# A change to a kernel

A Trainium2 kernel in raw Bass. Each change is traced through the code before it is run; then its result is given, and at the end why.

## The inputs

From the reference program:

~~~python
kernel_name = 'mk_conv_preact_d2_conv_nchw512_r4_cc65c7'
~~~

The reference program's inputs, by name, type and shape:

~~~text
x: float32 [32, 128, 16, 16]
L0_conv_grid1: float32 [128, 12]
L0_conv_base_w1: float32 [16, 128]
L0_conv_spline_w1: float32 [16, 128, 8]
L0_conv_scaler1: float32 [16, 128]
L0_conv_grid2: float32 [16, 12]
L0_conv_base_w2: float32 [128, 16]
L0_conv_spline_w2: float32 [128, 16, 8]
L0_conv_scaler2: float32 [128, 16]
L1_conv_w_pw1: float32 [256, 128]
L1_conv_w_pw2: float32 [128, 256]
L1_conv_star_scale: float32 [1]
L1_conv_star_bias: float32 [1]
L1_conv_rw_fc1_w: float32 [64, 128, 1, 1]
L1_conv_rw_fc1_b: float32 [64]
L1_conv_rw_conv_w: float32 [64, 64, 1, 1]
L1_conv_rw_conv_b: float32 [64]
L1_conv_rw_fc2_w: float32 [1024, 64, 1, 1]
L1_conv_rw_fc2_b: float32 [1024]
L1_conv_sp_fc1_w: float32 [64, 128, 3, 3]
L1_conv_sp_fc1_b: float32 [64]
L1_conv_sp_fc2_w: float32 [1024, 64, 3, 3]
L1_conv_sp_fc2_b: float32 [1024]
L1_conv_complex_weights: float32 [16, 9, 4, 2]
L1_conv_spatial_weights: float32 [16, 16, 4]
~~~

## The kernel

This version passes the check below. Parts that the changes do not touch are left out, as marked.

~~~python
from contextlib import ExitStack
import numpy as np
import concourse.bass as bass
from concourse import mybir
F32 = mybir.dt.float32
F16 = mybir.dt.float16
BF16 = mybir.dt.bfloat16
I32 = mybir.dt.int32
ALU = mybir.AluOpType
ACT = mybir.ActivationFunctionType
AX = mybir.AxisListType.X
P = 128
NB = 32
C = 128
SIDE = 16
HW = SIDE * SIDE
MED = 2 * C
NF = 4
HID = 64
TAPS = 9
PAD = SIDE + 2
KH = 16
KNOTS = 12
ORDER = 3
NK = KNOTS - 1 - ORDER
GROUP = 4
EPS = 1e-5
FMAX = 3.4028235e38
IT = 4
NIT = NB // IT
PAIRS = 5
GROUPS = 6
LEFT_PART = [0, 0, 0, 1, 1, 2]
RIGHT_PART = [0, 1, 2, 0, 1, 0]
X_CHUNKS = 8
HALF = NB // 2
def pair_tap(p):
    return min(2 * p, TAPS - 2)
def slots():
    inner = range(1, SIDE // 2)
    half = SIDE // 2
    found = [((0, 0), (0, half)), ((half, 0), (half, half))]
    for first in (0, 1):
        for ky in range(first, SIDE, 2):
            found += [((ky, kx), (ky, kx)) for kx in inner]
        for ky in range(first, half, 2):
            if ky:
                found += [((ky, kx), (ky, kx)) for kx in (0, half)]
    assert len(found) == P
    return found
# ... lines 51 to 79 left out
    def __init__(self, eng, sem):
        self.eng, self.sem, self.base, self.n = eng, sem, 0, 0
    def did(self, ins):
        ins.then_inc(self.sem, 1)
        self.n += 1
    def settle(self):
        self.eng.wait_ge(self.sem, self.base + self.n)
    def then(self, ins):
        self.did(ins)
        self.settle()
    def enter(self, start, i, per):
        self.base, self.n = start + i * per, 0
    def leave(self, start, rounds, per):
        assert self.n == per, self.n
        self.base, self.n = start + rounds * per, 0
EARLY = {"ident": P, "group": P, "grid1": KNOTS, "spline1": NK * KH, "base1": KH, "scaler1": KH}
KAN2 = {"grid2": KNOTS, "spline2": NK * C, "base2": C, "scaler2": C}
LATER = {"conv": TAPS * HID, "rw1": HID, "pw1": MED, "rwc": P, "pw2": MED, "logit_bias": 16, "hidden_bias": 3,
         "star": 2, "forward": 4 * 64, "inverse": 2 * P, "pixel_filters": 2 * NF}
SYM = {"sym": 4 * 2 * P, "filters": 2 * 2 * NF}
def columns(pack, name):
    lo = sum(list(pack.values())[:list(pack).index(name)])
    return slice(lo, lo + pack[name])
def build(nc, x, early, kan2, later, sym, branch_r, branch_s, out):
    ctx = ExitStack()
    with ctx:
        def sb(name, shape, dt=F32):
            return ctx.enter_context(nc.sbuf_tensor(name, shape, dt))
        def ps(name, shape, dt=F32):
            return ctx.enter_context(nc.psum_tensor(name, shape, dt))
        def sem(name):
            return ctx.enter_context(nc.semaphore(name))
# ... lines 112 to 117 left out
        def of(tensor, pack, name):
            return tensor[:, columns(pack, name)]
# ... lines 120 to 175 left out
        r2_pair = sb("r2_pair", [P, 2])
        r2_sum = sb("r2_sum", [P, NIT, 2])
        rows = sb("rows", [P, 3, 2, SIDE])
        win = sb("win", [P, 3, 3, NIT, 2])
        win_p = sb("win_p", [P, PAIRS, NB])
        r2_p = sb("r2_p", [HID, NB])
# ... lines 182 to 208 left out
        scaled, split_hi, split_lo = sem("scaled"), sem("split_hi"), sem("split_lo")
        filt_done, filt_copied, filt_cols, filt_ready = (sem(n) for n in ("filt_done", "filt_copied", "filt_cols", "filt_ready"))
        dist_ready, rel_ready, gm_in, gm_out, var_ready, std_ready, kan_in, kan_sig, kan_rhs, kan_done, coef_ready = (
            [sem(f"{name}{half}") for half in range(2)] for name in (
                "dist_ready", "rel_ready", "gm_in", "gm_out", "var_ready", "std_ready", "kan_in", "kan_sig",
                "kan_rhs", "kan_done", "coef_ready"))
        tables_set = sem("tables_set")
        x1_ready, logits_read = sem("x1_ready"), sem("logits_read")
        zh_ready, zl_ready, z_kept = sem("zh_ready"), sem("zl_ready"), sem("z_kept")
        rw1_done, conv_done, rwc_done = sem("rw1_done"), sem("conv_done"), sem("rwc_done")
        r1_ready, s1_ready, r2_ready = sem("r1_ready"), sem("s1_ready"), sem("r2_ready")
        r2_kept, win_ready = sem("r2_kept"), sem("win_ready")
        sums_ready, logits_done, copied, turned, soft_in, soft_exp = (sem(n) for n in (
# ... lines 222 to 231 left out
        def one(ap, n):
            if isinstance(n, int):
                return ap[:, n]
            return ap[:, bass.ds(n, 1)].squeeze(1)
        def half_of(half):
            return slice(half * HALF, (half + 1) * HALF)
# ... lines 238 to 243 left out
            def load(n):
                sp.dma_start(x_all[:, n * k:(n + 1) * k, :],
                             x[n * k:(n + 1) * k].rearrange("b c h w -> c b (h w)")).then_inc(in_x[n], 16)
# ... lines 247 to 260 left out
        def _(pool):
# ... lines 262 to 283 left out
            def places(half, layer):
                n = (C, KH)[layer]
                images = half_of(half)
                pool.wait_ge(inv_ready, 2)
                pool.wait_ge(dist_ready[half], layer + 1)
                for k in range(1, ORDER + 1):
                    m = KNOTS - k
                    pool.tensor_tensor(k_rel[0:n, k - 1, 0:m, images], k_dist[0:n, 0:m, images],
                                       k_inv[0:n, layer, k - 1, 0:m].unsqueeze(2).broadcast_to([n, m, HALF]), ALU.mult).then_inc(rel_ready[half], 1)
# ... lines 293 to 297 left out
            def residual(it):
                pool.wait_ge(zl_ready, it + 1)
                images = slice(it * IT, it * IT + IT) if isinstance(it, int) else bass.ds(it * IT, IT)
                for n, op in enumerate((ALU.mult, ALU.add)):
                    pool.tensor_tensor(x_all[:, images, :], x_all[:, images, :],
                                       coef[:, n, images].unsqueeze(2).broadcast_to([P, IT, HW]), op).then_inc(x1_ready, 1)
                    if n == 0:
                        pool.wait_ge(x1_ready, 2 * it + 1)
            residual(0)
            places(1, 1)
            pool.memset(rt_cols[:, :, :, :], 0.0).then_inc(zeroed, 1)
            with pool.Fori(1, NIT) as it:
                residual(it)
            def products(i):
                pool.wait_ge(terms_ready, 3 * i + 3)
                if not isinstance(i, int) or i >= 1:
                    pool.wait_ge(y_done, i)
                halved = [t[:, :, :, :].rearrange("p m a (o s) -> p m a o s", o=2) for t in (t_re, t_im)]
                pool.tensor_tensor(prod[:, :, :, 0, :], halved[0][:, :, 0], halved[1][:, :, 1], ALU.subtract).then_inc(prod_ready, 1)
                pool.tensor_tensor(prod[:, :, :, 1, :], halved[0][:, :, 1], halved[1][:, :, 0], ALU.add).then_inc(prod_ready, 1)
            def unfold(i):
                pool.wait_ge(folded_ready, i + 1)
                if not isinstance(i, int) or i >= 1:
                    pool.wait_ge(fin_ready, i)
                pool.tensor_tensor(waves[:, 0, :], folded[:, 0, :], folded[:, 1, :], ALU.add).then_inc(waves_ready, 1)
                pool.tensor_tensor(waves[:, 1, :], folded[:, 0, :], folded[:, 1, :], ALU.subtract).then_inc(waves_ready, 1)
                pool.wait_ge(waves_ready, 2 * i + 2)
                pool.wait_ge(sp_added, i + 1)
                pool.tensor_tensor(one(x_all, i), one(x_all, i), waves[:, :, :].rearrange("p u s -> p (u s)"), ALU.add).then_inc(fin_ready, 1)
# ... lines 327 to 334 left out
        def _(act):
# ... lines 336 to 342 left out
            def deviation(half, n):
                act.wait_ge(const_set, 1)
                act.wait_ge(var_ready[half], n)
                act.activation(small[:, 0, half_of(half)], gm_var[half], ACT.Sqrt, bias=eps[:, 0:1]).then_inc(std_ready[half], 1)
            def sigmoid_sum(half, layer):
                n, sums = ((KH, kan_hid), (C, kan_out))[layer]
                act.wait_ge(kan_done[half], layer + 1)
                act.activation(k_in[0:n, 1, half_of(half)], sums[half][0:n, :], ACT.Sigmoid).then_inc(kan_sig[half], 1)
            def sigmoid_in(half, layer):
                n = (C, KH)[layer]
                act.wait_ge(kan_in[half], layer + 1)
                act.activation(k_in[0:n, 1, half_of(half)], k_in[0:n, 0, half_of(half)], ACT.Sigmoid).then_inc(kan_sig[half], 1)
# ... lines 355 to 363 left out
            act.wait_ge(filt_done, 2)
            act.activation(filters[:, :], bank[4].bitcast(BF16)[:, 0:512], ACT.Identity).then_inc(filt_ready, 1)
            sigmoid_sum(0, 1)
            deviation(0, 2)
            def z_high(it, u):
                if not isinstance(it, int) or it >= 2:
                    act.wait_ge(conv_done, it - 1)
                    act.wait_ge(rw1_done, it - 1)
                    act.wait_ge(z_kept, 2 * it - 2)
                for k in range(IT):
                    b = it * IT + k
                    act.activation(zpad[u][:, 0, k, 1:SIDE + 1, 1:SIDE + 1],
                                   one(x_all, b).rearrange("p (h w) -> p h w", w=SIDE), ACT.Identity,
                                   bias=one(coef[:, 3, :].unsqueeze(2), b),
                                   scale=one(coef[:, 2, :].unsqueeze(2), b)).then_inc(zh_ready, 1)
            def hidden(it, u):
                act.wait_ge(rw1_done, it + 1)
                if not isinstance(it, int) or it >= 1:
                    act.wait_ge(rwc_done, it)
                act.activation(r1[:, :], bank[2 + u], ACT.Relu, bias=bias_col[:, 1:2], scale=w_max[:, 1:2]).then_inc(r1_ready, 1)
                act.wait_ge(conv_done, it + 1)
                if not isinstance(it, int) or it >= 1:
                    act.wait_ge(win_ready, it)
                    act.wait_ge(r2_kept, it)
                act.activation(s1[:, :, :, :].rearrange("p j h w -> p (j h w)"), bank[u], ACT.Relu,
                               bias=bias_col[:, 0:1], scale=w_max[:, 0:1]).then_inc(s1_ready, 1)
                act.wait_ge(rwc_done, it + 1)
                if not isinstance(it, int) or it >= 1:
                    act.wait_ge(r2_ready, 2 * it)
                for j in range(2):
                    act.activation(r2[:, j, :], bank[5 + u][:, j * HW:(j + 1) * HW], ACT.Relu,
                                   bias=bias_col[:, 2:3], accum_out=r2_pair[:, j:j + 1]).then_inc(r2_ready, 1)
            act.wait_ge(zeroed, 2)
            act.wait_ge(coef_ready[0], 1)
            z_high(0, 0)
            deviation(1, 1)
            sigmoid_in(1, 0)
            z_high(1, 1)
            sigmoid_sum(1, 0)
            hidden(0, 0)
            sigmoid_in(1, 1)
            z_high(2, 0)
            sigmoid_sum(1, 1)
            hidden(1, 1)
            deviation(1, 2)
            act.activation(scratch[:, :], eps[:, 0:1], ACT.Exp).then_inc(tables_set, 1)
            act.wait_ge(coef_ready[1], 1)
            with act.Fori(1, 3) as j:
                z_high(2 * j + 1, 1)
                hidden(2 * j, 0)
                z_high(2 * j + 2, 0)
                hidden(2 * j + 1, 1)
            def logits_copy(half):
                act.wait_ge(logits_done, half + 1)
                if half:
                    act.wait_ge(turned, 1)
                act.activation(by_image[:, :, :].rearrange("p s m -> p (s m)"), bank[7 - half], ACT.Identity).then_inc(copied, 1)
            def exponentials(half):
                act.wait_ge(soft_in, half + 1)
                act.activation(logit, logit, ACT.Exp).then_inc(soft_exp, 1)
            def repeated_parts(half):
                for g in range(GROUPS):
                    part = LEFT_PART[g]
                    if g != LEFT_PART.index(part):
                        act.wait_ge(rt_ready, 3 * half + part + 1)
                        act.activation(rt_cols[:, half * HALF:(half + 1) * HALF, :, g * 8:g * 8 + 8].rearrange("p b m c -> p c m b"),
                                       rt_part[part][:, :, :].rearrange("p (c m) b -> p c m b", m=2), ACT.Identity).then_inc(rt_dup, 1)
            def relu_square(i):
                act.wait_ge(v_done, i + 1)
                if not isinstance(i, int) or i >= 1:
                    act.wait_ge(sq_ready, i)
                act.activation(relu_v[:, :], bank[0], ACT.Relu, scale=w_max[:, 2:3]).then_inc(relu_ready, 1)
                act.wait_ge(relu_ready, i + 1)
                if not isinstance(i, int) or i >= 1:
                    act.wait_ge(xp_ready, i)
                act.activation(sq_v[:, :], relu_v[:, :], ACT.Square).then_inc(sq_ready, 1)
            def spectrum(i):
                act.wait_ge(dft_done, i + 1)
                if not isinstance(i, int) or i >= 1:
                    act.wait_ge(terms_ready, 3 * i)
                act.activation(spec[:, :, :, :].rearrange("p m a s -> p (m a s)"), bank[2], ACT.Identity).then_inc(spec_ready, 1)
            def spatial_mix(i):
                act.wait_ge(w_done, i + 1)
                if not isinstance(i, int) or i >= 1:
                    act.wait_ge(qt_ready, i)
                act.activation(swt[:, :, :], mixed_pixel, ACT.Identity).then_inc(sw_ready, 1)
            def route_copy(i):
                act.wait_ge(rt_done, i + 1)
                if not isinstance(i, int) or i >= 1:
                    act.wait_ge(w_done, i)
                act.activation(route[:, :, :], bank[7][:, 0:2 * P].rearrange("p (m c) -> p m c", m=2), ACT.Identity).then_inc(rt_out, 1)
            def y_copy(i):
                act.wait_ge(y_done, i + 1)
                if not isinstance(i, int) or i >= 1:
                    act.wait_ge(folded_done, i)
                act.activation(y_sb[:, :, :].rearrange("p a d -> p (a d)"), bank[1][:, 0:2 * C], ACT.Identity).then_inc(y_ready, 1)
            def folded_copy(i):
                act.wait_ge(folded_done, i + 1)
                if not isinstance(i, int) or i >= 1:
                    act.wait_ge(waves_ready, 2 * i)
                act.activation(folded[:, :, :].rearrange("p u s -> p (u s)"), bank[7][:, 2 * P:], ACT.Identity).then_inc(folded_ready, 1)
            logits_copy(0)
            z_high(7, 1)
            hidden(6, 0)
            relu_square(0)
            exponentials(0)
            spectrum(0)
            relu_square(1)
            hidden(7, 1)
            repeated_parts(0)
            route_copy(0)
            spatial_mix(0)
            spectrum(1)
            relu_square(2)
            logits_copy(1)
            route_copy(1)
            spatial_mix(1)
            y_copy(0)
            route_copy(2)
            exponentials(1)
            folded_copy(0)
            def round_of(i):
                relu_square(i + 2)
                spectrum(i + 1)
                spatial_mix(i + 1)
                route_copy(i + 2)
                y_copy(i)
                folded_copy(i)
            repeated_parts(1)
            with act.Fori(1, NB - 2) as i:
                round_of(i)
            spectrum(NB - 1)
            spatial_mix(NB - 1)
            y_copy(NB - 2)
            folded_copy(NB - 2)
            y_copy(NB - 1)
            folded_copy(NB - 1)
        @block.vector
        def _(dve):
            steps = Steps(dve, dve_step)
            tt = dve.tensor_tensor
            dve.memset(eps[:, :], EPS).then_inc(const_set, 1)
            dve.memset(ones[:, :], 1.0).then_inc(const_set, 1)
            dve.wait_ge(in_early, 16)
            tt(kan1_t[:, 0:NK, :], kan1_t[:, 0:NK, :],
               scaler1_sb.unsqueeze(1).broadcast_to([C, NK, KH]), ALU.mult).then_inc(kan_w_ready, 1)
            dve.tensor_copy(ident_b[:, :], ident).then_inc(const_set, 1)
            def inverses(layer, n, grid):
                for k in range(1, ORDER + 1):
                    steps.did(tt(k_den[0:n, layer, k - 1, 0:KNOTS - k], grid[:, k:KNOTS], grid[:, 0:KNOTS - k], ALU.subtract))
                steps.settle()
                for k in range(1, ORDER + 1):
                    last = dve.reciprocal(k_inv[0:n, layer, k - 1, 0:KNOTS - k], k_den[0:n, layer, k - 1, 0:KNOTS - k])
                    if k < ORDER:
                        steps.did(last)
                last.then_inc(inv_ready, 1)
            inverses(0, C, grid1_sb)
            dve.wait_ge(in_kan2, 16)
            inverses(1, KH, grid2_sb)
            def statistics(n):
                dve.wait_ge(in_x[n], 16)
                for b in range(n * NB // X_CHUNKS, (n + 1) * NB // X_CHUNKS):
                    steps.did(dve.bn_stats(stats[:, b, :], x_all[:, b, :]))
            t0, t1, t2, t3, t4, t5 = (small[:, n, :] for n in range(1, 7))
            def channel_stats(half):
                images = half_of(half)
                m_e, m_o, v_e, v_o = (stats[:, images, n] for n in (1, 4, 2, 5))
                steps.settle()
                steps.did(tt(t0[:, images], m_e, m_o, ALU.add))
                steps.did(tt(t1[:, images], m_e, m_o, ALU.subtract))
                steps.did(tt(t2[:, images], v_e, v_o, ALU.add))
                steps.settle()
                dve.tensor_scalar(mean[:, images], t0[:, images], 0.5, None, ALU.mult).then_inc(gm_in[half], 1)
                steps.then(dve.scalar_tensor_tensor(out=t3[:, images], in0=t1[:, images], scalar=0.25, in1=t1[:, images],
                                                    op0=ALU.mult, op1=ALU.mult))
                steps.did(dve.scalar_tensor_tensor(out=var[:, images], in0=t2[:, images], scalar=1.0 / HW, in1=t3[:, images],
                                                   op0=ALU.mult, op1=ALU.add))
                dve.wait_ge(gm_in[half], 1)
            def group_spread(half, n):
                images = half_of(half)
                dve.wait_ge(gm_out[half], n)
                steps.did(dve.tensor_copy(g_mean[:, images], gm_mean[half]))
                steps.then(tt(t0[:, images], mean[:, images], gm_mean[half], ALU.subtract))
                steps.then(tt(t4[:, images], t0[:, images], t0[:, images], ALU.mult))
                tt(t5[:, images], t4[:, images], var[:, images], ALU.add).then_inc(gm_in[half], 1)
            def inverse_deviation(half, n):
                images = half_of(half)
                dve.wait_ge(std_ready[half], n)
                steps.then(dve.reciprocal(small[:, 7, images], small[:, 0, images]))
            def kan_input(half):
                images = half_of(half)
                inverse_deviation(half, 1)
                steps.then(tt(t1[:, images], t0[:, images], small[:, 7, images], ALU.mult))
                steps.did(tt(nan_mask[:, images], t1[:, images], t1[:, images], ALU.is_equal))
                steps.then(dve.memset(t2[:, images], 0.0))
                steps.then(dve.copy_predicated(t2[:, images], nan_mask[:, images], t1[:, images]))
                dve.tensor_scalar(k_in[:, 0, images], t2[:, images], FMAX, -FMAX, ALU.min, ALU.max).then_inc(kan_in[half], 1)
                dve.wait_ge(kan_in[half], 1)
            def kan_layer(half, layer):
                n, grid = ((C, grid1_sb), (KH, grid2_sb))[layer]
                images = half_of(half)
                s = k_in[0:n, 0, images].unsqueeze(1)
                full = [n, KNOTS, HALF]
                tt(k_dist[0:n, :, images], s.broadcast_to(full), grid.unsqueeze(2).broadcast_to(full), ALU.subtract).then_inc(dist_ready[half], 1)
                dve.wait_ge(dist_ready[half], layer + 1)
                steps.then(dve.tensor_scalar(k_ge[0:n, :, images], k_dist[0:n, :, images], 0.0, None, ALU.is_ge))
                steps.then(dve.scalar_tensor_tensor(out=k_bas[0:n, :, images], in0=k_dist[0:n, 1:KNOTS, images], scalar=0.0,
                                                    in1=k_ge[0:n, 0:KNOTS - 1, images], op0=ALU.is_lt, op1=ALU.mult))
                for k in range(1, ORDER + 1):
                    m = KNOTS - k
                    dve.wait_ge(rel_ready[half], ORDER * layer + k)
                    steps.then(tt(k_t[0:n, 0:m, images], k_rel[0:n, k - 1, 0:m, images], k_bas[0:n, 0:m, images], ALU.mult))
                    steps.then(tt(k_u[0:n, 0:m - 1, images], k_t[0:n, 0:m - 1, images], k_t[0:n, 1:m, images], ALU.subtract))
                    if k < ORDER:
# ... lines 578 to 582 left out
            def kan_hidden(half):
                images = half_of(half)
                dve.wait_ge(kan_sig[half], 2)
                tt(k_in[0:KH, 0, images], kan_hid[half][0:KH, :], k_in[0:KH, 1, images], ALU.mult).then_inc(kan_in[half], 1)
                dve.wait_ge(kan_in[half], 2)
# ... lines 588 to 600 left out
            def z_coefficients(half):
                images = half_of(half)
                ca, cb, cza, czb = (coef[:, n, images] for n in range(4))
                inverse_deviation(half, 2)
                steps.did(tt(cza, ca, small[:, 7, images], ALU.mult))
                steps.then(tt(t1[:, images], cb, g_mean[:, images], ALU.subtract))
                tt(czb, t1[:, images], small[:, 7, images], ALU.mult).then_inc(coef_ready[half], 1)
                dve.wait_ge(coef_ready[half], 1)
# ... lines 609 to 635 left out
            def z_low(it, u):
                base = it * IT
                for k in range(IT):
                    steps.did(dve.tensor_scalar(z32[:, k, :], one(x_all, base + k), one(cza.unsqueeze(2), base + k),
                                                one(czb.unsqueeze(2), base + k), ALU.mult, ALU.add))
                steps.settle()
                dve.wait_ge(zh_ready, base + IT)
                inner = zpad[u][:, :, :, 1:SIDE + 1, 1:SIDE + 1]
                z4 = z32[:, :, :].rearrange("p k (h w) -> p k h w", w=SIDE)
                tt(inner[:, 1], z4, inner[:, 0], ALU.subtract).then_inc(zl_ready, 1)
                dve.wait_ge(zl_ready, it + 1)
                kept = z_all[:, bass.ds(base, IT), :, :] if not isinstance(base, int) else z_all[:, base:base + IT, :, :]
                for part in range(2):
                    dve.tensor_copy(kept[:, :, part, :].rearrange("p k (h w) -> p k h w", w=SIDE),
                                    inner[:, part]).then_inc(z_kept, 1)
            def windows(it):
                dve.wait_ge(s1_ready, it + 1)
                flat = s1[:, :, :, :].rearrange("p j h w -> p (j h) w")
                mid = rows[:, 1, :, :].rearrange("p j h -> p (j h)")
                steps.then(dve.tensor_reduce(mid, flat, AX, ALU.add))
                steps.did(tt(rows[:, 0, :, :], rows[:, 1, :, :], s1[:, :, :, SIDE - 1], ALU.subtract))
                steps.then(tt(rows[:, 2, :, :], rows[:, 1, :, :], s1[:, :, :, 0], ALU.subtract))
                def at(ky):
                    w = win[:, ky]
                    return w[:, :, it, :] if isinstance(it, int) else w[:, :, bass.ds(it, 1), :].squeeze(2)
                steps.then(dve.tensor_reduce(at(1), rows[:, :, :, :], AX, ALU.add))
                steps.did(tt(at(0), at(1), rows[:, :, :, SIDE - 1], ALU.subtract))
                tt(at(2), at(1), rows[:, :, :, 0], ALU.subtract).then_inc(win_ready, 1)
                dve.wait_ge(win_ready, it + 1)
                steps.settle()
                dve.wait_ge(r2_ready, 2 * it + 2)
                dve.tensor_copy(one(r2_sum, it), r2_pair[:, :]).then_inc(r2_kept, 1)
            z_low(0, 0)
            kan_input(1)
            kan_layer(1, 0)
            z_low(1, 1)
            kan_hidden(1)
            kan_layer(1, 1)
            windows(0)
            image_coefficients(1)
            z_low(2, 0)
            group_spread(1, 2)
            z_coefficients(1)
            start = steps.base + steps.n
            per = 2 * (IT + 5)
            with dve.Fori(1, 3) as j:
                steps.enter(start - per, j, per)
                windows(2 * j - 1)
                z_low(2 * j + 1, 1)
                windows(2 * j)
                z_low(2 * j + 2, 0)
            steps.leave(start, 2, per)
            def image_sums(half):
                dve.wait_ge(zeroed, 4)
                if half:
                    dve.wait_ge(logits_done, 1)
                its = slice(half * NIT // 2, (half + 1) * NIT // 2)
                dve.wait_ge(r2_kept, its.stop)
                win_b = win_p[:, :, :].rearrange("p q (n g j) -> p q n g j", g=2, j=2)[:, :, its]
                taps = win[:, :, :, :, :].rearrange("p a b n j -> p (a b) n j")[:, :, its]
                r2_b = r2_p[:, :].rearrange("p (n g j) -> p n g j", g=2, j=2)[:, its]
                for g in range(2):
                    rows_g = slice(HID * g, HID * g + HID)
                    for u in range(2):
                        rows_u = slice(HID * u, HID * u + HID)
                        dve.tensor_scalar(win_b[rows_u, 0:4, :, g, :], taps[rows_g, u:8:2], 1.0 / HW, None, ALU.mult).then_inc(sums_ready, 1)
                    dve.tensor_scalar(win_b[HID:P, 4, :, g, :], taps[rows_g, 8], 1.0 / HW, None, ALU.mult).then_inc(sums_ready, 1)
                    dve.tensor_scalar(r2_b[:, :, g, :], r2_sum[rows_g, its, :], 1.0 / HW, None, ALU.mult).then_inc(sums_ready, 1)
            by_filter = logit.rearrange("p (s f m) b -> p s f (m b)", s=2, f=NF)
            over = [P, 2, NF, 2 * HALF]
            sm = rt_max[:, 0:2, :]
            def logits(half):
                dve.wait_ge(turned, half + 1)
                tt(logit, bank[7 - half][:, 0:16 * HALF].rearrange("p (t b) -> p t b", b=HALF),
                   bias_t.unsqueeze(2).broadcast_to([P, 16, HALF]), ALU.add).then_inc(logits_read, 1)
                dve.wait_ge(logits_read, half + 1)
                steps.then(dve.tensor_reduce(sm, by_filter.rearrange("p s f q -> p s q f"), AX, ALU.max))
                tt(by_filter, by_filter, sm.unsqueeze(2).broadcast_to(over), ALU.subtract).then_inc(soft_in, 1)
            def routing(half):
                dve.wait_ge(soft_exp, half + 1)
                steps.then(dve.tensor_reduce(sm, by_filter.rearrange("p s f q -> p s q f"), AX, ALU.add))
                steps.then(dve.reciprocal(rt_max[:, 2:4, :], sm))
                steps.then(tt(by_filter, by_filter, rt_max[:, 2:4, :].unsqueeze(2).broadcast_to(over), ALU.mult))
                dve.wait_ge(zeroed, 6)
                if half:
                    dve.wait_ge(rt_dup, 3)
                src = logit
                for part in range(3):
                    g = LEFT_PART.index(part)
                    own = rt_cols[:, half * HALF:(half + 1) * HALF, :, g * 8:g * 8 + 8].rearrange("p b m c -> p c m b")
                    if part < 2:
                        dve.tensor_copy(rt_part[part][:, :, :], src).then_inc(rt_ready, 1)
                        dve.wait_ge(rt_ready, 3 * half + part + 1)
                        steps.did(dve.tensor_copy(own, rt_part[part][:, :, :].rearrange("p (c m) b -> p c m b", m=2)))
                        steps.then(tt(rt_res, src, rt_part[part][:, :, :], ALU.subtract))
                        src = rt_res
                    else:
                        dve.tensor_copy(own, src.rearrange("p (c m) b -> p c m b", m=2)).then_inc(rt_ready, 1)
            def halves(i):
                dve.wait_ge(sq_ready, i + 1)
                if not isinstance(i, int) or i >= 1:
                    dve.wait_ge(xt_done, i)
                dve.tensor_scalar(xp.rearrange("p t m -> p (t m)"), sq_v, star[:, 0:1],
                                  star[:, 1:2], ALU.mult, ALU.add).then_inc(xp_ready, 1)
                dve.wait_ge(xp_ready, i + 1)
                if not isinstance(i, int) or i >= 1:
                    dve.wait_ge(dft_done, i)
                    dve.wait_ge(eo_ready, i)
                steps.did(tt(eo[:, 0, :], xp[:, 0, :], xp[:, 1, :], ALU.add))
                steps.settle()
                tt(eo[:, 1, :], xp[:, 0, :], xp[:, 1, :], ALU.subtract).then_inc(eo_ready, 1)
            def terms(i):
                dve.wait_ge(spec_ready, i + 1)
                dve.wait_ge(w_done, i + 1)
                if not isinstance(i, int) or i >= 1:
                    dve.wait_ge(prod_ready, 2 * i)
                wide_shape = [P, 2, 2, P - 2]
                tt(t_re[:, :, :, 2:P], spec[:, :, :, 2:P], mixed_slot[:, :, 0, 2:P].unsqueeze(2).broadcast_to(wide_shape), ALU.mult).then_inc(terms_ready, 1)
                tt(t_im[:, :, :, 2:P], spec[:, :, :, 2:P], mixed_slot[:, :, 1, 2:P].unsqueeze(2).broadcast_to(wide_shape), ALU.mult).then_inc(terms_ready, 1)
                tt(t_re[:, :, :, 0:2], spec[:, :, :, 0:2], mixed_slot[:, :, :, 0:2], ALU.mult).then_inc(terms_ready, 1)
            def spatial(i):
                dve.wait_ge(sw_ready, i + 1)
                dve.wait_ge(xt_done, i + 1)
                if not isinstance(i, int) or i >= 1:
                    dve.wait_ge(sp_done, i)
                tt(qt[:, :, :], bank[5].rearrange("p (m s) -> p m s", m=2), swt[:, :, :], ALU.mult).then_inc(qt_ready, 1)
            def finish(i):
                dve.wait_ge(sp_done, i + 1)
                tt(one(x_all, i), bank[6][:, 0:HW], one(x_all, i), ALU.add).then_inc(sp_added, 1)
            image_sums(0)
            windows(5)
            z_low(7, 1)
            logits(0)
            halves(0)
            windows(6)
            routing(0)
            halves(1)
            windows(7)
            image_sums(1)
            terms(0)
            spatial(0)
            halves(2)
            terms(1)
            logits(1)
            spatial(1)
            dve.wait_ge(x1_ready, 2 * NIT)
            finish(0)
            routing(1)
            def round_of(i):
                terms(i + 1)
                halves(i + 2)
                spatial(i + 1)
                finish(i)
            start = steps.base + steps.n
            with dve.Fori(1, NB - 2) as i:
                steps.enter(start - 1, i, 1)
                round_of(i)
            steps.leave(start, NB - 3, 1)
            terms(NB - 1)
            spatial(NB - 1)
            finish(NB - 2)
            finish(NB - 1)
        @block.tensor
        def _(pe):
            mm = pe.matmul
            def turn(dst, src, n):
                return pe.transpose(dst, src, ident[0:n, 0:n])
            pe.wait_ge(in_sym, 16)
            for part in range(2):
                for k in range(4):
                    u, c = divmod(k, 2)
                    last = mm(bank[5][:, part * NF:(part + 1) * NF], sym_sb[:, u, c, part * P:(part + 1) * P],
                              cw_sb[:, u, c:2 * NF:2], start=(k == 0), stop=(k == 3))
            last.then_inc(filt_done, 1)
            def group_means(half, n):
                pe.wait_ge(gm_in[half], 2 * n - 1)
                mm(gm_mean[half], group, mean[:, half_of(half)], start=True, stop=True).then_inc(gm_out[half], 1)
            def group_variances(half, n):
                pe.wait_ge(gm_in[half], 2 * n)
                mm(gm_var[half], group, small[:, 6, half_of(half)], start=True, stop=True).then_inc(var_ready[half], 1)
            def kan_sums(half, layer):
                n, w, dst, outputs = ((C, kan1_t, kan_hid[half], KH), (KH, kan2_t, kan_out[half], C))[layer]
                pe.wait_ge(kan_w_ready, 2)
                for k in range(NK + 1):
                    if k in (0, NK):
                        pe.wait_ge(kan_rhs[half], 2 * layer + 1 + k // NK)
                    for o in range(0, outputs, 32):
                        outs = slice(o, min(o + 32, outputs))
                        last = mm(dst[outs, :], w[:, k, outs], k_rhs[0:n, k, half_of(half)], start=(k == 0), stop=(k == NK))
                last.then_inc(kan_done[half], 1)
            pe.wait_ge(in_early, 16)
            group_means(0, 1)
            group_variances(0, 1)
            pe.wait_ge(max_cols, 3)
            turn(bank[0][0:3, 128:256], maxima[:, :], P).then_inc(max_rows, 1)
            kan_sums(0, 0)
            pe.wait_ge(max_diag, 1)
            pe.wait_ge(const_set, 3)
            mm(bank[0][:, 256:259], ones[:, :], maxima_d[:, :], start=True, stop=True).then_inc(max_done, 1)
            pe.wait_ge(filt_cols, 2 * GROUPS)
            for n in range(4):
                last = pe.transpose(bank[4].bitcast(BF16)[:, n * P:(n + 1) * P], f_cols[:, n, :], ident_b[:, :])
            last.then_inc(filt_done, 1)
            kan_sums(0, 1)
            group_means(0, 2)
            group_variances(0, 2)
            group_means(1, 1)
            group_variances(1, 1)
            pe.wait_ge(split_lo, 1)
            passes = ((conv_h, 0), (conv_l, 0), (conv_h, 1))
            def pointwise(it, u):
                pe.wait_ge(zl_ready, it + 1)
                if not isinstance(it, int) or it >= 2:
                    pe.wait_ge(r1_ready, it - 1)
                    pe.wait_ge(s1_ready, it - 1)
                    pe.wait_ge(r2_ready, 2 * it - 2)
                for n, (w, part) in enumerate(passes):
                    for g in range(2):
                        last = mm(bank[2 + u][HID * g:HID * g + HID, :], w[:, TAPS, :],
                                  zpad[u][:, part, 2 * g:2 * g + 2, 1:SIDE + 1, 1:SIDE + 1], start=(n == 0), stop=(n == 2))
                last.then_inc(rw1_done, 1)
            def taps(u, n):
                w, part = passes[n]
                for t in range(TAPS):
                    dy, dx = divmod(t, 3)
                    for g in range(2):
                        last = mm(bank[u][HID * g:HID * g + HID, :], w[:, t, :],
                                  zpad[u][:, part, 2 * g:2 * g + 2, dy:dy + SIDE, dx:dx + SIDE],
                                  start=(n == 0 and t == 0), stop=(n == 2 and t == TAPS - 1))
                if n == 2:
                    last.then_inc(conv_done, 1)
            def second_pointwise(it, u):
                pe.wait_ge(r1_ready, it + 1)
                mm(bank[5 + u], rwc_t, r1[:, :], start=True, stop=True).then_inc(rwc_done, 1)
            def branches(it, u):
                pointwise(it, u)
                for n in range(3):
                    taps(u, n)
                second_pointwise(it, u)
            pointwise(0, 0)
            for n in range(3):
                taps(0, n)
            kan_sums(1, 0)
            pointwise(1, 1)
            taps(1, 0)
            second_pointwise(0, 0)
            taps(1, 1)
            kan_sums(1, 1)
            taps(1, 2)
            group_means(1, 2)
            second_pointwise(1, 1)
            group_variances(1, 2)
            with pe.Fori(1, 3) as j:
                branches(2 * j, 0)
                branches(2 * j + 1, 1)
            def logits(half):
                pe.wait_ge(in_branch, 32)
                pe.wait_ge(sums_ready, 8 * (half + 1))
                for p in range(PAIRS):
                    for f in range(NF):
                        mm(bank[7 - half][NB * f:NB * f + NB, 0:MED], win_p[:, p, :], sp_t[:, p, f, :],
                           start=(p == 0), stop=(p == PAIRS - 1))
                for f in range(NF):
                    last = mm(bank[7 - half][NB * f:NB * f + NB, MED:2 * MED], r2_p[:, :], rwf_t[:, f, :], start=True, stop=True)
                last.then_inc(logits_done, 1)
            def turn_logits(half):
                pe.wait_ge(copied, half + 1)
                dst = bank[7 - half][:, 0:16 * HALF].rearrange("p (s f m b) -> p s m f b", s=2, f=NF, m=2)
                pick = ident.rearrange("p (f b) -> p f b", f=NF)[:, :, half * HALF:(half + 1) * HALF]
                for s in range(2):
                    for m in range(2):
                        last = mm(dst[:, s, m], by_image[:, s, m * P:(m + 1) * P], pick, start=True, stop=True)
                last.then_inc(turned, 1)
            logits(0)
            branches(6, 0)
            def expand(i):
                if not isinstance(i, int) or i >= 1:
                    pe.wait_ge(relu_ready, i)
                z = one(z_all, i)
                for t in range(2):
                    cols = slice(t * P, (t + 1) * P)
                    for n, (part, w) in enumerate(((0, pw1_h), (1, pw1_h), (0, pw1_l))):
                        last = mm(bank[0][:, t * MED:(t + 1) * MED], z[:, part, cols], w, start=(n == 0), stop=(n == 2))
                last.then_inc(v_done, 1)
            def transform(i):
                pe.wait_ge(eo_ready, i + 1)
                if not isinstance(i, int) or i >= 1:
                    pe.wait_ge(spec_ready, i)
                dst = bank[2].rearrange("p (m a s) -> p m a s", m=2, a=2)
                for odd in range(2):
                    for m in range(2):
                        last = mm(dst[:, m, :, 64 * odd:64 * odd + 64], eo[:, odd, m * P:(m + 1) * P], forward[:, odd, :, :],
                                  start=True, stop=True)
                last.then_inc(dft_done, 1)
                if not isinstance(i, int) or i >= 1:
                    pe.wait_ge(qt_ready, i)
                for m in range(2):
                    for t in range(2):
                        last = turn(bank[5][:, m * HW + t * P:m * HW + (t + 1) * P], xp[:, t, m * P:(m + 1) * P], P)
                last.then_inc(xt_done, 1)
            def mix(i):
                pe.wait_ge(rt_out, i + 1)
                if not isinstance(i, int) or i >= 1:
                    pe.wait_ge(terms_ready, 3 * i)
                    pe.wait_ge(sw_ready, i)
                for m in range(2):
                    for side in range(2):
                        last = mm(bank[4 - side][:, m * HW:(m + 1) * HW], route[:, m, :], filters[:, side * HW:(side + 1) * HW],
                                  start=True, stop=True)
                last.then_inc(w_done, 1)
            def turn_route(i):
                if isinstance(i, int) and i == 0:
                    pe.wait_ge(rt_ready, 3)
                    pe.wait_ge(rt_dup, 3)
                if not isinstance(i, int) or i >= 1:
                    pe.wait_ge(rt_out, i)
                if not isinstance(i, int) or i >= 3:
                    pe.wait_ge(folded_ready, i - 2)
                cols = one(rt_cols, i)
                for m in range(2):
                    last = mm(bank[7][:, m * P:(m + 1) * P], cols[:, m, :], ident_b[:, :], start=True, stop=True)
                last.then_inc(rt_done, 1)
            def reduce(i):
                pe.wait_ge(prod_ready, 2 * i + 2)
                if not isinstance(i, int) or i >= 1:
                    pe.wait_ge(y_ready, i)
                for odd in range(2):
                    for m in range(2):
                        last = mm(bank[1][:, odd * C:(odd + 1) * C], prod[:, m, odd].rearrange("p a s -> p (a s)"), pw2_t[:, m, :],
                                  start=(m == 0), stop=(m == 1))
                last.then_inc(y_done, 1)
            def compose(i, turned_routes):
                pe.wait_ge(qt_ready, i + 1)
                if not isinstance(i, int) or i >= 1:
                    pe.wait_ge(sp_added, i)
                for m in range(2):
                    last = mm(bank[6][:, 0:HW], pw2_t[:, m, :], qt[:, m, :], start=(m == 0), stop=(m == 1))
                last.then_inc(sp_done, 1)
                pe.wait_ge(y_ready, i + 1)
                pe.wait_ge(rt_out, turned_routes)
                if not isinstance(i, int) or i >= 1:
                    pe.wait_ge(folded_ready, i)
                for odd in range(2):
                    last = mm(bank[7][:, (2 + odd) * P:(3 + odd) * P], y_sb[:, odd, :], inverse[:, odd, :], start=True, stop=True)
                last.then_inc(folded_done, 1)
            turn_logits(0)
            pe.wait_ge(z_kept, 2)
            pe.wait_ge(s1_ready, NIT - 1)
            expand(0)
            pointwise(NIT - 1, 1)
            taps(1, 0)
            pe.wait_ge(r2_ready, 2 * NIT - 2)
            transform(0)
            taps(1, 1)
            expand(1)
            taps(1, 2)
            second_pointwise(NIT - 1, 1)
            pe.wait_ge(logits_read, 1)
            pe.wait_ge(filt_ready, 1)
            turn_route(0)
            mix(0)
            transform(1)
            expand(2)
            logits(1)
            turn_route(1)
            mix(1)
            pe.wait_ge(s1_ready, NIT)
            reduce(0)
            turn_logits(1)
            turn_route(2)
            pe.wait_ge(logits_read, 2)
            compose(0, 3)
            def round_of(i):
                expand(i + 2)
                transform(i + 1)
                mix(i + 1)
                turn_route(i + 2)
                reduce(i)
                compose(i, i + 3)
            with pe.Fori(1, 6) as i:
                round_of(i)
            pe.wait_ge(rt_ready, 6)
            pe.wait_ge(rt_dup, 6)
            with pe.Fori(6, NB - 2) as i:
                round_of(i)
            transform(NB - 1)
            mix(NB - 1)
            reduce(NB - 2)
            compose(NB - 2, NB)
            reduce(NB - 1)
            compose(NB - 1, NB)
def packed(pack, rows, parts):
    assert list(parts) == list(pack)
    flat = [np.reshape(parts[name], (rows, pack[name])) for name in pack]
    return np.ascontiguousarray(np.concatenate(flat, axis=1))
def layout(inputs):
    given = {name.split("_conv_", 1)[-1]: np.asarray(a) for name, a in inputs.items()}
    con = {name: a.astype(np.float32) for name, a in constants().items()}
    twice = lambda a: np.concatenate([a, a])
    rwc = np.zeros((P, P), np.float32)
    rwc[:HID, :HID] = rwc[HID:, HID:] = given["rw_conv_w"][:, :, 0, 0].T
    early = packed(EARLY, P, {
        "ident": con["ident"], "group": con["group"], "grid1": given["grid1"],
        "spline1": given["spline_w1"].transpose(1, 2, 0), "base1": given["base_w1"].T, "scaler1": given["scaler1"].T,
    })
    kan2 = packed(KAN2, KH, {
        "grid2": given["grid2"], "spline2": given["spline_w2"].transpose(1, 2, 0),
        "base2": given["base_w2"].T, "scaler2": given["scaler2"].T,
    })
    later = packed(LATER, P, {
        "conv": given["sp_fc1_w"].reshape(HID, C, TAPS).transpose(1, 2, 0), "rw1": given["rw_fc1_w"][:, :, 0, 0].T,
        "pw1": given["w_pw1"].T, "rwc": rwc, "pw2": given["w_pw2"].reshape(C, 2, P).transpose(2, 1, 0),
        "logit_bias": np.concatenate([given["sp_fc2_b"], given["rw_fc2_b"]]).reshape(16, P).T,
        "hidden_bias": np.stack([twice(given[n]) for n in ("sp_fc1_b", "rw_fc1_b", "rw_conv_b")], axis=1),
        "star": np.broadcast_to(np.concatenate([given["star_scale"], given["star_bias"]]), (P, 2)),
        "forward": con["forward"], "inverse": con["inverse"],
        "pixel_filters": given["spatial_weights"].reshape(2, P, NF).transpose(1, 0, 2),
    })
    sym = packed(SYM, 72, {
        "sym": con["sym"], "filters": given["complex_weights"].reshape(2, 72, 2 * NF).transpose(1, 0, 2),
    })
    branch_r = given["rw_fc2_w"][:, :, 0, 0].T
    by_tap = given["sp_fc2_w"].reshape(NF * MED, HID, TAPS).transpose(2, 1, 0)
    branch_s = np.stack([by_tap[pair_tap(p):pair_tap(p) + 2].reshape(2 * HID, NF * MED) for p in range(PAIRS)], axis=1)
    return {"x": given["x"], "early": early, "kan2": kan2, "later": later, "sym": sym,
            "branch_r": np.ascontiguousarray(branch_r), "branch_s": branch_s.reshape(P, -1)}
def kernel(**inputs):
    import concourse.bacc as bacc
    from concourse.bass_utils import run_bass_kernel_spmd
    nc = bacc.Bacc("TRN2", target_bir_lowering=False, num_devices=1)
    arrays, args = {}, []
    for name, a in layout(inputs).items():
        arrays[f"in_{name}"] = a = np.ascontiguousarray(a)
        args.append(nc.dram_tensor(f"in_{name}", a.shape, mybir.dt.from_np(a.dtype), kind="ExternalInput").ap())
    args.append(nc.dram_tensor("out_0", (NB, C, SIDE, SIDE), F32, kind="ExternalOutput").ap())
    build(nc, *args)
    r = run_bass_kernel_spmd(nc, [arrays], core_ids=[0])
    return r.results[0]["out_0"]
~~~

## The check

Each version is built for the chip and then run in the instruction-level simulator with its race detector on. The run must end, and the outputs must be finite and agree with the reference within bounds. A version can fail by a data race, a semaphore race, a deadlock, NaN or inf, wrong values, a read of memory that it has not written, or a refusal by the build. The simulator fills memory that was never written with NaN and refuses most reads of bytes that still belong to an earlier tile.

## Change 1, to the kernel above

~~~diff
--- before.py
+++ after.py
@@ -464,20 +464,20 @@
                 act.activation(folded[:, :, :].rearrange("p u s -> p (u s)"), bank[7][:, 2 * P:], ACT.Identity).then_inc(folded_ready, 1)
             logits_copy(0)
             z_high(7, 1)
+            exponentials(0)
             hidden(6, 0)
             relu_square(0)
-            exponentials(0)
+            repeated_parts(0)
             spectrum(0)
+            route_copy(0)
             relu_square(1)
             hidden(7, 1)
-            repeated_parts(0)
-            route_copy(0)
             spatial_mix(0)
+            route_copy(1)
             spectrum(1)
             relu_square(2)
+            spatial_mix(1)
             logits_copy(1)
-            route_copy(1)
-            spatial_mix(1)
             y_copy(0)
             route_copy(2)
             exponentials(1)
@@ -764,20 +764,20 @@
                 tt(one(x_all, i), bank[6][:, 0:HW], one(x_all, i), ALU.add).then_inc(sp_added, 1)
             image_sums(0)
             windows(5)
+            logits(0)
             z_low(7, 1)
-            logits(0)
+            routing(0)
+            windows(6)
             halves(0)
-            windows(6)
-            routing(0)
             halves(1)
+            terms(0)
             windows(7)
+            spatial(0)
             image_sums(1)
-            terms(0)
-            spatial(0)
             halves(2)
             terms(1)
+            spatial(1)
             logits(1)
-            spatial(1)
             dve.wait_ge(x1_ready, 2 * NIT)
             finish(0)
             routing(1)
@@ -907,7 +907,7 @@
                         last = mm(dst[:, s, m], by_image[:, s, m * P:(m + 1) * P], pick, start=True, stop=True)
                 last.then_inc(turned, 1)
             logits(0)
-            branches(6, 0)
+            pointwise(6, 0)
             def expand(i):
                 if not isinstance(i, int) or i >= 1:
                     pe.wait_ge(relu_ready, i)
@@ -979,6 +979,9 @@
                     last = mm(bank[7][:, (2 + odd) * P:(3 + odd) * P], y_sb[:, odd, :], inverse[:, odd, :], start=True, stop=True)
                 last.then_inc(folded_done, 1)
             turn_logits(0)
+            for n in range(3):
+                taps(0, n)
+            second_pointwise(6, 0)
             pe.wait_ge(z_kept, 2)
             pe.wait_ge(s1_ready, NIT - 1)
             expand(0)
@@ -986,19 +989,20 @@
             taps(1, 0)
             pe.wait_ge(r2_ready, 2 * NIT - 2)
             transform(0)
+            pe.wait_ge(logits_read, 1)
+            turn_route(0)
             taps(1, 1)
             expand(1)
+            pe.wait_ge(filt_ready, 1)
+            pe.wait_ge(r1_ready, NIT)
+            mix(0)
             taps(1, 2)
             second_pointwise(NIT - 1, 1)
-            pe.wait_ge(logits_read, 1)
-            pe.wait_ge(filt_ready, 1)
-            turn_route(0)
-            mix(0)
+            turn_route(1)
             transform(1)
             expand(2)
+            mix(1)
             logits(1)
-            turn_route(1)
-            mix(1)
             pe.wait_ge(s1_ready, NIT)
             reduce(0)
             turn_logits(1)
~~~

### Trace

1. The hunks, in order.
- ACT prologue: `exponentials(0)` moves before `hidden(6, 0)`. `repeated_parts(0)` and `route_copy(0)` move up around `spectrum(0)`. `route_copy(1)` goes before `spectrum(1)`, and `spatial_mix(1)` before `logits_copy(1)`. Touched: `logit`, `rt_cols`, `route`, `swt`, `by_image`; `soft_exp`, `rt_dup`, `rt_out`, `sw_ready`, `copied`.
- DVE prologue: `logits(0)` goes before `z_low(7, 1)`; `routing(0)`, `terms(0)` and `spatial(0)` move earlier; `spatial(1)` goes before `logits(1)`. Touched: `logit`, `qt`, `t_re`, `t_im`, `logits_read`, `qt_ready`.
- PE: `branches(6, 0)` becomes `pointwise(6, 0)`.
- PE: its taps and `second_pointwise` follow `turn_logits(0)`.
- PE: `turn_route(0)` and `mix(0)` rise into the taps of round 7, with a new wait `pe.wait_ge(r1_ready, NIT)`; `turn_route(1)` rises, and `mix(1)` precedes `logits(1)`. Banks 3, 4, 6, 7.

2. Does ACT's early `exponentials(0)` stall? It needs `soft_in` 1, from DVE `logits(0)`, which needs `turned` 1. PE issues `turn_logits(0)` after `pointwise(6, 0)` and `copied` 1, and ACT's `logits_copy(0)` comes first. DVE's earlier `windows(5)` needs `s1_ready` 6, from the loop. So `soft_exp` 1 arrives.

3. `hidden(6, 0)` needs `rw1_done` 7, `conv_done` 7 and `rwc_done` 7. The split branch supplies all three after `turn_logits(0)`, which touches only bank 7, while the split matmuls use banks 2, 0 and 5. `win_ready` 6 and `r2_kept` 6 come from `windows(5)`.

4. DVE next: `z_low(7, 1)` has `zh_ready` 32 from `z_high(7, 1)`; `routing(0)` has `soft_exp` 1; `windows(6)` has `s1_ready` 7 and `r2_ready` 14. `expand(0)` follows `s1_ready` 7, so bank 0 has been read, and `relu_square(0)` feeds `halves(0)`.

5. Is `turn_route(0)` safe in bank 7? `logits_read` 1 says DVE has read the turned logits. Its `rt_ready` 3 and `rt_dup` 3 come from `routing(0)` and `repeated_parts(0)`, the latter right after `relu_square(0)`, whose `expand(0)` is already issued. `transform(0)` before it gets `eo_ready` 1 from `halves(0)`. No cycle here.

6. Does `mix(0)` collide with round 7 in bank 3? `bank[4 - side]` covers banks 4 and 3, and bank 3 holds `pointwise(7, 1)`. The added `r1_ready` 8 follows ACT's read of `bank[2 + u]`. ACT reaches that read after `spectrum(0)`, `route_copy(0)` and `relu_square(1)`; the last needs `v_done` 2 from `expand(1)`, issued before the wait. Bank 4's filters were copied by `filt_ready`. The Trainium skill's PSUM page asks for a semaphore guard by bank, and this is one.

7. Then `taps(1, 2)` and `second_pointwise(7, 1)` let `hidden(7, 1)` finish. `terms(0)` has `w_done` 1; `windows(7)` has `r2_ready` 16; `spatial(0)` has `sw_ready` 1. `turn_route(1)` has `rt_out` 1, `transform(1)` has `qt_ready` 1, and `mix(1)` has `rt_out` 2, `terms_ready` 3 and `sw_ready` 1. `logits(1)` writes bank 6 after `sums_ready` 16, which follows `r2_kept` 8, so round 7's read of bank 6 is over.

8. DVE then runs `halves(2)` (`sq_ready` 3 after `expand(2)`) and `terms(1)` (`spec_ready` 2, `w_done` 2, `prod_ready` 2). Both proceed.

9. What does the moved `spatial(1)` need? `sw_ready` 2 and `xt_done` 2 are available. With i = 1 the guard `if not isinstance(i, int) or i >= 1` is true, so `dve.wait_ge(sp_done, 1)` runs. The printed increment of `sp_done` is in `compose`: `last.then_inc(sp_done, 1)`. The first call is `compose(0, 3)`.

10. What stands before `compose(0, 3)` on PE? `reduce(0)`, `turn_logits(1)` and `turn_route(2)`, then `pe.wait_ge(logits_read, 2)`. The second increment of `logits_read` is in DVE `logits(1)`, through `.then_inc(logits_read, 1)`. That call now follows `spatial(1)` in DVE's stream.

11. DVE holds at `sp_done` 0 < 1; PE holds at `logits_read` 1 < 2. Each needs what the other issues later. ACT does not help: after `route_copy(2)`, `exponentials(1)` waits for `soft_in` 2, also from `logits(1)`. In the old order `logits(1)` came before `spatial(1)`, so PE passed and `compose(0, 3)` freed DVE.

12. Buffers declared in omitted lines may alias, and that cannot be judged here. The cycle of steps 9 to 11 rests on printed waits and holds on every schedule; the earlier reorderings showed no race. The forecast is a hang.

Verdict before the run: it deadlocks (chance of passing: 2 in 100).

### Result

The version deadlocked.

~~~text
DeadlockException: Deadlock detected!
simulate(): machine quiescent with 16 timeline(s) still parked — deadlock:
  core 0 I-1491: parked on SemWait { wait: SyncWait { sync_type: semaphore, id: 192, ant_name: Some("sp_done"), wait_mode: sem_ge_imm, wait_value: Some(1), wait_reg: None }, receive_overhead_ns: 7 }
  core 0 I-192: parked on SemWait { wait: SyncWait { sync_type: semaphore, id: 195, ant_name: Some("folded_ready"), wait_mode: sem_ge_imm, wait_value: Some(1), wait_reg: None }, receive_overhead_ns: 35 }
  core 0 I-2270: parked on SemWait { wait: SyncWait { sync_type: semaphore, id: 155, ant_name: Some("logits_read"), wait_mode: sem_ge_imm, wait_value: Some(2), wait_reg: None }, receive_overhead_ns: 12 }
  core 0 I-2542: parked on SemWait { wait: SyncWait { sync_type: semaphore, id: 197, ant_name: Some("fin_ready"), wait_mode: sem_ge_reg, wait_value: None, wait_reg: Some("SP_tmp_69") }, receive_overhead_ns: 0 }
  core 0 I-618: parked on SemWait { wait: SyncWait { sync_type: semaphore, id: 171, ant_name: Some("soft_in"), wait_mode: sem_ge_imm, wait_value: Some(2), wait_reg: None }, receive_overhead_ns: 8 }
[cut]
~~~

## Trying a fix

Steps 9 to 11 name this fault: DVE is parked on `sp_done` 1 in `spatial(1)`, PE on `logits_read` 2 before `compose(0, 3)`. ACT's `soft_in` 2 and the `folded_ready` 1 wait are downstream. DVE `logits(1)` must precede `spatial(1)`; dropping either guard would unprotect `qt` or bank 6.

~~~diff
--- before.py
+++ after.py
@@ -777,6 +777,6 @@
             halves(2)
             terms(1)
+            logits(1)
             spatial(1)
-            logits(1)
             dve.wait_ge(x1_ready, 2 * NIT)
             finish(0)
~~~

DVE `logits(1)` needs only `turned` 2, which PE supplies after `reduce(0)`, whose `prod_ready` 2 rests on `terms(0)`. Its `logits_read` 2 then admits `compose(0, 3)`, and `sp_done` 1 frees `spatial(1)`. No count changes, and the tail after `terms(1)` returns to the passing order. The other moves stay. A left-out alias among the buffers used earlier remains the risk, though the run reached the deadlock without a reported race. Chance of passing: 88 in 100.

The patched version passed the check.

The pass confirms that the cycle is gone and that no second fault stood behind it in this check; the patched version was not run on a chip. The swap cures the fault without a new wait. It gives up one part of the change, the early `spatial(1)`, and keeps the other moves, which passed together but were not tested one by one. The printed code shows no second place to mend.

## Why change 1 failed

The rule is that a block may not wait for an increment whose own queue first waits for something issued behind that block. Here it comes from the `qt` reuse guard in `spatial`, which does nothing at i = 0 and first acts at i = 1. Before the change, DVE issued `logits(1)` first.

A chip would hang too (not run): the Trainium skill's page on debugging hangs names unsatisfiable semaphore waits as a usual cause.

The trace in hindsight. Steps 9 to 11 decided it, and they hold: they give the two waits that the message shows. Step 3 makes a false statement: it says that the split branch supplies all three counts after `turn_logits(0)`, but `rw1_done` 7 comes from `pointwise(6, 0)`, which PE issues before `turn_logits(0)`; `conv_done` 7 and `rwc_done` 7 come after it. The slip does not touch the verdict, because `hidden(6, 0)` still gets all three. The patched version differs from the failing one only in the order of `logits(1)` and `spatial(1)`, and it passed, so the other moved blocks, the early `mix(0)` among them, hold together under this check. Step 12 left aliasing in omitted declarations open; the patched version's run reported no fault from it.

To carry over. When a block moves earlier on one engine's queue, check its buffer-reuse wait as well as its data waits: find the first increment it needs, list every wait before that increment on its own queue, and see whether any is fed by a block now behind the moved one.
